# Edge-filtered tokens through windowed attention and a top-two mixture-of-experts block

A Trainium2 kernel in raw Bass, and a series of changes to it. Each change is traced through the code, then its result is given.

Each image is turned to gray, filtered by band matmuls, joined with text rows, normalised and sent through windowed attention with 16 heads, then routed to two experts per token whose tiles are computed in later loops. The first loop is a software pipeline: body `i` finishes the attention of image `i - 1`, does most of that of image `i`, prepares image `i + 1`, and does the projection of image `i - 1` and the routing of image `i - 2`. The tensor engine writes all its results to one PSUM tensor `ps`: banks 0 to 3 hold scores, 4 and 5 attention outputs, and `FB` and `FB + 1` (6 and 7) are shared by the filters, values, projection, logits and positions. The scalar and vector engines evacuate these banks, the GpSimd engine adds biases and scatters rows, and the sync engine moves data. Counting semaphores, compared in the loop with values computed from the image index, are the order between engines.

## The inputs

The reference program's inputs, by name, type and shape:

~~~text
x: float32 [16, 3, 256, 256]
txt: float32 [16, 128, 256]
L0_tok_scharr: float32 [2, 1, 3, 3]
L0_attn_qkv_w: float32 [768, 256]
L0_attn_qkv_b: float32 [768]
L0_attn_proj_w: float32 [256, 256]
L0_attn_proj_b: float32 [256]
L0_ffn_gate_w: float32 [8, 256]
L0_ffn_gate_b: float32 [8]
L0_ffn_w1: float32 [8, 256, 352]
L0_ffn_b1: float32 [8, 352]
L0_ffn_w3: float32 [8, 256, 352]
L0_ffn_b3: float32 [8, 352]
L0_ffn_w2: float32 [8, 352, 256]
L0_ffn_b2: float32 [8, 256]
L0_ffn_sw1: float32 [256, 352]
L0_ffn_sb1: float32 [352]
L0_ffn_sw3: float32 [256, 352]
L0_ffn_sb3: float32 [352]
L0_ffn_sw2: float32 [352, 256]
L0_ffn_sb2: float32 [256]
~~~

## The kernel

This version passes the check below. Parts that the changes do not touch are left out, as marked.

~~~python
from contextlib import ExitStack
import concourse.bass as bass
from concourse import mybir
F32 = mybir.dt.float32
F16 = mybir.dt.float16
U32 = mybir.dt.uint32
I32 = mybir.dt.int32
ALU = mybir.AluOpType
ACT = mybir.ActivationFunctionType
AX = mybir.AxisListType.X
P = 128
IMG = 256
C = 256
KC = C // P
HEADS, HD = 16, 16
QUADS, G = 4, 4
WINDOW = 64
SCALE = HD ** -0.5
SPAN = P + WINDOW
EPS = 1e-5
HID = 352
HC = 3
HLAST = HID - 2 * P
TW = 2 * P
GRAY_W = (0.2989, 0.587, 0.114)
FB = 6
def tile_count(tokens, experts):
    n = (2 * tokens + experts * (TW - 1)) // TW
    return n + n % 2
def head_of(q, g):
    return 8 * (q // 2) + 2 * g + q % 2
def need(eng, sem, value):
    if not (isinstance(value, int) and value <= 0):
        eng.wait_ge(sem, value)
def program(nc, x, txt, scharr, qkv_w, qkv_b, proj_w, proj_b, gate_w, gate_b, w1, b1, w3, b3, w2, b2,
            sw1, sb1, sw3, sb3, sw2, sb2, k_ident, k_shift, k_seam_sel, k_seam_part, k_mask_a, k_mask_t, k_aug_l, k_aug_c,
            k_parity, k_before, k_tri, k_ebase, k_pad, k_tile, out):
    B = x.shape[0]
    E = w1.shape[0]
    EA = E + 1
    T = (IMG + txt.shape[1]) // P
    N = T * P
    REGION = B * N + TW
    NT = tile_count(B * N, E)
    NW = KC * HID
    xs_d = nc.dram_tensor("xs_scratch", (E * REGION, C), F32, kind="Internal").ap()
    ys_d = nc.dram_tensor("ys_scratch", (NT * TW, C), F32, kind="Internal").ap()
    h1_d = nc.dram_tensor("h1_scratch", (B, P, T, C), F32, kind="Internal").ap()
    x2_d = nc.dram_tensor("x2_scratch", (B, P, 2, KC, N), F16, kind="Internal").ap()
    with ExitStack() as ctx:
        def sb(name, shape, dt=F32):
            return ctx.enter_context(nc.sbuf_tensor(name, shape, dt))
        ps = ctx.enter_context(nc.psum_tensor("ps", [P, 8, 512], F32))
# ... lines 54 to 79 left out
        w1_l = sb("w1_l", [P, EA, KC, HID], F16)
        w3_h = sb("w3_h", [P, EA, KC, HID], F16)
        w3_l = sb("w3_l", [P, EA, KC, HID], F16)
        w2_h = sb("w2_h", [P, EA, HC, C], F16)
        w2_l = sb("w2_l", [P, EA, HC, C], F16)
        with ExitStack() as pa:
            def sa(name, shape, dt=F32):
                return pa.enter_context(nc.sbuf_tensor(name, shape, dt))
            stage = sa("stage", [P, 2 * NW + HC * C])
            nat = stage[:, 0:8 * C].rearrange("p (j c) -> p j c", c=C)
            ident_h = sa("ident_h", [P, P], F16)
            mask_a = sa("mask_a", [P, HEADS, SPAN], F16)
            mask_t = sa("mask_t", [P, 512], F16)
            aug_l = sa("aug_l", [P, T, QUADS, P], F16)
            aug_c = sa("aug_c", [P, N], F16)
            parity = sa("parity", [P, 2])
            filt = sa("filt", [P, 18])
            band_h = sa("band_h", [P, 6, P], F16)
            band_l = sa("band_l", [P, 6, P], F16)
            seam_w = sa("seam_w", [P, 2, P], F16)
            seam = sa("seam", [64, IMG], F16)
            seam_part = sa("seam_part", [P, 1])
            bq4 = sa("bq4", [P, 6])
            bv = sa("bv", [P, C])
            pb = sa("pb", [P, C])
# ... lines 105 to 121 left out
            rstd = sa("rstd", [P, 2, T])
            xn1 = sa("xn1", [P, T, C])
            xT_h = sa("xT_h", [P, KC, N], F16)
            xT_l = sa("xT_l", [P, KC, N], F16)
# ... lines 126 to 167 left out
        with ExitStack() as pe_:
            def se(name, shape, dt=F32):
                return pe_.enter_context(nc.sbuf_tensor(name, shape, dt))
# ... lines 171 to 189 left out
        s = {n: ctx.enter_context(nc.semaphore(n)) for n in (
# ... lines 191 to 206 left out
        def row(v):
            return v.rearrange("(a n) -> a n", a=1)
        def rows_of(c):
            return P if c < HC - 1 else HLAST
        def bank_tiles(k):
            return ps[:, FB + k, :].rearrange("p (t d) -> p t d", t=2) if k == 0 else ps[:, FB + 1:FB + 2, 0:C]
        def shifted(line):
            return bass.AP(tensor=line.tensor, offset=line.offset, ap=[line.ap[0], [1, 3], [1, IMG]])
# ... lines 215 to 225 left out
        def after_next(i):
            return not (isinstance(i, int) and i + 2 >= B)
# ... lines 228 to 236 left out
        def in_slot(n, par):
            return 8 * n + 8 * (2 - par)
        @block.sync
        def _(sp):
# ... lines 241 to 245 left out
            for dst, src in ((ident, k_ident), (shift, k_shift), (seam_sel, k_seam_sel), (seam_part, k_seam_part), (parity, k_parity), (mask_a, k_mask_a), (mask_t, k_mask_t),
                             (aug_l, k_aug_l), (aug_c, k_aug_c)):
                sp.dma_start(dst[:], src).then_inc(s["consts"], 16)
            def load_x(n):
                need(sp, s["gray_lo"], n)
# ... lines 251 to 258 left out
            for dst, src in ((bv, row(qkv_b[2 * C:3 * C])), (pb, row(proj_b)), (sb2b, row(sb2)), (gb, row(gate_b))):
                sp.dma_start(dst[:, :], src.to_broadcast([P, src.shape[1]])).then_inc(s["consts2"], 16)
            for dst, src in ((before, k_before), (tri, k_tri), (ebase, k_ebase), (padbase, k_pad)):
                sp.dma_start(dst[:], src).then_inc(s["consts2"], 16)
            sp.wait_ge(s["pads"], 2)
            for dst, be, bs in ((rows_b1, b1, sb1), (rows_b3, b3, sb3)):
# ... lines 265 to 279 left out
            def store(n):
                need(sp, s["h1s"], n + 1)
                sp.dma_start(h1_d[n], h1[:, :, :]).then_inc(s["h1_out"], 16)
                need(sp, s["x2l"], n + 1)
                sp.dma_start(x2_d[n], x2[:, :, :, :]).then_inc(s["x2_out"], 16)
            def body(i, par, back1, back2, last):
                if not last:
                    load_txt(i + 1)
# ... lines 288 to 304 left out
            def rows(dram, r):
                return dram[bass.ds(r, TW), :].rearrange("(t p) d -> p t d", p=P)
# ... lines 307 to 312 left out
            def body_b(j, par, last):
                if not (isinstance(j, int) and j + 2 >= NT):
                    load_tile(j + 2, par, j + 1)
# ... lines 316 to 318 left out
            def load_x2(n, par):
                need(sp, s["cup"], 6 * n - 6)
                sp.dma_start(x2c[:, par], x2_d[n]).then_inc(s[f"cx{par}"], 16)
            def load_h1(n, par):
                need(sp, s["cacc"], 3 * n - 3)
                sp.dma_start(h1c[:, par], h1_d[n]).then_inc(s[f"ch{par}"], 16)
# ... lines 325 to 338 left out
        def _(pe):
# ... lines 340 to 342 left out
            def turn(slot, in_, n):
                return nc.tensor.transpose(ps[:, slot // 4, P * (slot % 4):P * (slot % 4) + n], in_, ident[0:n, 0:n])
# ... lines 345 to 356 left out
            pe.wait_ge(s["filt_done"], 1)
            pe.wait_ge(s["ident_h"], 1)
            pe.wait_ge(s["consts2"], 16 * N_CONST2)
            def conv(n, f, filters=range(2)):
                pe.wait_ge(s["gray_lo"], n + 1)
                pe.wait_ge(s["seam"], 128 * n + 128)
                for q in filters:
                    o = ps[:, FB + f, q * IMG:(q + 1) * IMG]
                    for dx in range(3):
                        i = 3 * q + dx
                        nc.tensor.matmul(o, band_h[:, i, :], gray_h[:, f, dx:dx + IMG], start=dx == 0, stop=False)
                        nc.tensor.matmul(o, band_h[:, i, :], gray_l[:, f, dx:dx + IMG], start=False, stop=False)
                        nc.tensor.matmul(o, band_l[:, i, :], gray_h[:, f, dx:dx + IMG], start=False, stop=False)
                    r = slice(32 * f, 32 * f + 12)
                    last = nc.tensor.matmul(o, seam_w[r, q, :], seam[r, :],
                                            start=False, stop=True)
                if q == 1:
                    last.then_inc(s["conv"], 1)
            def turn_rows(src, sem):
                for k in range(KC):
                    for t in range(T):
                        last = nc.tensor.transpose(ps[:, FB + k, t * P:(t + 1) * P], src[:, t, k * P:(k + 1) * P], ident[:, :])
                last.then_inc(sem, 1)
            def qk(n, c):
# ... lines 381 to 384 left out
                last.then_inc(s["qk"], 1)
            def by_rows(lh, ll, rh, rl, sem, tiles=range(T)):
                for t in tiles:
                    for k in range(KC):
                        r = slice(t * P, (t + 1) * P)
                        last = mm3(ps[:, FB + t // 2, (t % 2) * C:(t % 2 + 1) * C], lh[:, k, r], ll[:, k, r],
                                   rh[:, k], rl[:, k], k == 0, k == KC - 1)
                if t == T - 1:
                    last.then_inc(sem, 1)
            def smax(n, par, q):
                need(pe, s["exp"], 16 * n + 4 * q)
                c, pr = q // 2, q % 2
                cols = [(t, 0 if t == 0 else t * P - WINDOW, (t + 1) * P, 0 if t == 0 else P + (t - 1) * SPAN) for t in range(T)]
                for t, lo, hi, at in cols:
                    for g in range(G):
                        r = slice(32 * g, 32 * g + 32)
                        nc.tensor.matmul(ps[:, g, at:at + hi - lo], q_h[r, par, pr, c, t * P:(t + 1) * P], k_h[r, par, c, lo:hi],
                                         start=t == 0, stop=False, skip_group_check=True)
                for g in range(G):
                    for t, lo, hi, at in cols:
                        last = nc.tensor.matmul(ps[:, g, at:at + hi - lo], ident_h[:, :], mask_a[:, head_of(q, g), SPAN - hi + lo:],
                                                start=False, stop=True, skip_group_check=True)
                last.then_inc(s["smax"], 1)
            def max_turn(n, q):
                pe.wait_ge(s["mx"], 4 * n + q + 1)
                for t in range(T):
                    last = nc.tensor.transpose(ps[:, 0, t * P:(t + 1) * P], mx[:, t, :], ident[:, :])
                last.then_inc(s["mxT"], 1)
            def masks(heads):
                for g in heads:
                    nc.tensor.matmul(ps[:, g, :], ident_h[:, :], mask_t[:, :], start=True, stop=False, skip_group_check=True)
            def scores(n, par, q, j):
                c, pr = q // 2, q % 2
                w = min(SPAN, N - j * P)
                km, qn, at = slice(j * P, (j + 1) * P), slice(j * P, j * P + w), j * SPAN
                for step in range(4):
                    for g in range(G):
                        r = slice(32 * g, 32 * g + 32)
                        kk, qq = ((k_h[r, par, c, km], q_h[r, par, pr, c, qn]), (k_h[r, par, c, km], q_l[r, par, pr, c, qn]),
                                  (k_l[r, par, c, km], q_h[r, par, pr, c, qn]), (aug_l[r, j, q, :], aug_r[r, qn]))[step]
                        ins = nc.tensor.matmul(ps[:, g, at:at + w], kk, qq, start=False, stop=step == 3, skip_group_check=True)
                        if j == T - 1 and step == 3:
                            ins.then_inc(s["st"], 1)
            def masks_and_first(n, par, q):
                masks(range(1, G))
                pe.wait_ge(s["aug"], 4 * n + q + 1)
                masks(range(1))
                scores(n, par, q, 0)
            def attend(n, par, q, g, t):
                if g == 0 and t == 0:
                    need(pe, s["ao"], 4 * n + q - 1)
                if t == 0:
                    pe.wait_ge(s["exp"], 16 * n + 4 * q + g + 1)
                hh = head_of(q, g)
                o = ps[:, 4 + q % 2, (t * G + g) * (HD + 1):(t * G + g + 1) * (HD + 1)]
                last = nc.tensor.matmul(o, prob[:, q % 2, g, t * SPAN:t * SPAN + P], v_aug[:, par, t, hh, :], start=True, stop=True)
                if t > 0:
                    last = nc.tensor.matmul(o[0:WINDOW], prob[:, q % 2, g, (t - 1) * SPAN + P:t * SPAN],
                                            v_aug[:, par, t - 1, hh, :], start=False, stop=True, skip_group_check=True)
                if g == G - 1 and t == T - 1:
                    last.then_inc(s["av"], 1)
            def attend_half(n, par, q, half):
                for g in range(2 * half, 2 * half + 2):
                    for t in range(T):
                        attend(n, par, q, g, t)
# ... lines 450 to 456 left out
            def position(n):
                pe.wait_ge(s["chosen"], n + 1)
                need(pe, s["pp"], n)
                for t in range(T):
                    o = ps[:, FB + 1, N + t * E:N + (t + 1) * E]
                    nc.tensor.matmul(o, tri[:, 0, :], chosen[:, t, :], start=True, stop=False)
                    for t2 in range(t):
                        nc.tensor.matmul(o, tri[:, 1, :], chosen[:, t2, :], start=False, stop=False)
                    last = nc.tensor.matmul(o, tri[:, 1, :], counts[:, :], start=False, stop=True)
                last.then_inc(s["pos"], 1)
            def front_x(n):
                pe.wait_ge(s["xn1"], n + 1)
                turn_rows(xn1, s["xT"])
            def value(tiles):
                by_rows(xT_h, xT_l, qkvT_h[:, :, 2 * C:], qkvT_l[:, :, 2 * C:], s["vps"], tiles)
            def tail_logits(n):
                pe.wait_ge(s["x2l"], n + 1)
                gate(n)
            conv(0, 0)
            conv(0, 1)
            pe.wait_ge(s["absd"], 2)
            front_x(0)
# ... lines 479 to 486 left out
            def body(i, par, back1, back2, last):
                smax(i, par, 0)
                if back1:
                    attend_half(i - 1, 1 - par, 3, 0)
                pe.wait_ge(s["k_lo"], 2 * i + 2)
                pe.wait_ge(s["q_ev"], 2 * i + 2)
                if back2:
                    tail_logits(i - 2)
                value(range(2))
                max_turn(i, 0)
                masks_and_first(i, par, 0)
                value(range(2, T))
                scores(i, par, 0, 1)
                scores(i, par, 0, 2)
                pe.wait_ge(s["vaug"], 2 * i + 2)
                if back2:
                    pe.wait_ge(s["lgs"], i - 1)
                if not last:
                    conv(i + 1, 0)
                    conv(i + 1, 1, (0,))
                if back1:
                    attend_half(i - 1, 1 - par, 3, 1)
                smax(i, par, 1)
                attend_half(i, par, 0, 0)
                if not last:
                    conv(i + 1, 1, (1,))
                max_turn(i, 1)
                masks_and_first(i, par, 1)
                if not last:
                    pe.wait_ge(s["absd"], 2 * i + 4)
                if back2:
                    position(i - 2)
                if back1:
                    pe.wait_ge(s["ao"], 4 * i)
                    turn_rows(ao, s["aoT"])
                scores(i, par, 1, 1)
                scores(i, par, 1, 2)
                if back2:
                    pe.wait_ge(s["pp"], i - 1)
                if back1:
                    pe.wait_ge(s["aol"], i)
                    by_rows(aoT_h, aoT_l, projT_h, projT_l, s["pj"])
                attend_half(i, par, 0, 1)
                pe.wait_ge(s["q_lo"], 4 * i + 4)
                smax(i, par, 2)
                attend_half(i, par, 1, 0)
                if back1:
                    pe.wait_ge(s["h1"], 2 * i)
                if not last:
                    front_x(i + 1)
                max_turn(i, 2)
                masks_and_first(i, par, 2)
                if not last:
                    pe.wait_ge(s["xTl"], i + 2)
                    qk(i + 1, 2)
                scores(i, par, 2, 1)
                scores(i, par, 2, 2)
                if not last:
                    qk(i + 1, 0)
                attend_half(i, par, 1, 1)
                smax(i, par, 3)
# ... lines 548 to 551 left out
                if back1:
                    pe.wait_ge(s["xn2"], i)
                    turn_rows(xn2[:, 1 - par], s["xT2"])
                max_turn(i, 3)
                masks_and_first(i, par, 3)
# ... lines 557 to 573 left out
            pe.wait_ge(s["ao"], 4 * B)
            pe.wait_ge(s["pp"], B - 1)
            turn_rows(ao, s["aoT"])
            pe.wait_ge(s["aol"], B)
            by_rows(aoT_h, aoT_l, projT_h, projT_l, s["pj"])
            pe.wait_ge(s["h1"], 2 * B)
            pe.wait_ge(s["xn2"], B)
            turn_rows(xn2[:, (B - 1) % 2], s["xT2"])
            tail_logits(B - 1)
            pe.wait_ge(s["lgs"], B)
            position(B - 1)
            pe.wait_ge(s["pp"], B)
            nc.tensor.matmul(ps[:, 0, 0:E], tri[:, 1, :], counts[:, :], start=True, stop=True).then_inc(s["total"], 1)
            pe.wait_ge(s["tab"], 1)
            pe.wait_ge(s["w_lo"], 4 * EA)
# ... lines 589 to 613 left out
            def expert(j):
                return pe.value_load(tile_tab[0:1, 0, bass.ds(j, 1)], min_val=0, max_val=E - 1)
            NB = dict(prod="prod", up="up", yps="yps")
# ... lines 617 to 637 left out
            NC = dict(prod="cprod", up="cup", yps="cyps")
# ... lines 639 to 655 left out
        def _(act):
            act.wait_ge(s["consts"], 16 * N_CONST)
            act.wait_ge(s["ones"], 1)
            nc.scalar.copy(ident_h[:, :], ident[:, :]).then_inc(s["ident_h"], 1)
            act.wait_ge(s["setup_t"], 1)
            for j in range(8):
# ... lines 662 to 671 left out
            def edge_abs(n, f):
                act.wait_ge(s["conv"], 2 * n + f + 1)
                need(act, s["edge"], 2 * n + f)
                nc.scalar.activation(ab[:, :, :], ps[:, FB + f, :].rearrange("p (q w) -> p q w", q=2), ACT.Abs, scale=0.5).then_inc(s["absd"], 1)
            def root(n, k):
                act.wait_ge(s["var1" if k == 0 else "var2"], n + 1)
                nc.scalar.activation(std[:, k, :], mv[:, k, :, 1], ACT.Sqrt, bias=eps[:, :]).then_inc(s["std1" if k == 0 else "std2"], 1)
            def xt_high(n):
                act.wait_ge(s["xT"], n + 1)
                need(act, s["vps"], n)
                nc.scalar.copy(xT_h[:, :, :], ps[:, FB:FB + 2, 0:N]).then_inc(s["xTh"], 1)
# ... lines 683 to 692 left out
            def softmax_exp(n, q):
                for g in range(G):
                    act.wait_ge(s["st"], 16 * n + 4 * q + g + 1)
                    if g == 0:
                        need(act, s["av"], 4 * n + q - 1)
                    nc.scalar.activation(prob[:, q % 2, g, :], ps[:, g, :], ACT.Exp).then_inc(s["exp"], 1)
            def ao_high(n):
                act.wait_ge(s["aoT"], n + 1)
                nc.scalar.copy(aoT_h[:, :, :], ps[:, FB:FB + 2, 0:N]).then_inc(s["aoh"], 1)
# ... lines 702 to 705 left out
            def gate_exp(n):
                act.wait_ge(s["lgs"], n + 1)
                nc.scalar.activation(rex[:, :, :], lgs[:, :, :], ACT.Exp).then_inc(s["rexp"], 1)
            def gray_high(n):
                act.wait_ge(s["gray"], n + 1)
                need(act, s["conv"], 2 * n)
                need(act, s["seam"], 128 * n)
                nc.scalar.copy(gray_h[:, :, 1:IMG + 1], gray).then_inc(s["gray_hi"], 1)
            gray_high(0)
            edge_abs(0, 0)
            edge_abs(0, 1)
            root(0, 0)
            gray_high(1)
            xt_high(0)
            qk_out(0, 0, 0)
            q_high(0, 0, 0)
            def body(i, par, back1, back2, last):
                qk_out(i, par, 1)
                q_high(i, par, 1)
                if back2:
                    gate_exp(i - 2)
                softmax_exp(i, 0)
                if not last:
                    edge_abs(i + 1, 0)
                    edge_abs(i + 1, 1)
                if back1:
                    ao_high(i - 1)
                if not last:
                    root(i + 1, 0)
                softmax_exp(i, 1)
                if not last:
                    xt_high(i + 1)
                if back1:
                    root(i - 1, 1)
                softmax_exp(i, 2)
                if not last:
                    qk_out(i + 1, 1 - par, 0)
                    q_high(i + 1, 1 - par, 0)
                if back1:
                    x2_high(i - 1)
                softmax_exp(i, 3)
# ... lines 747 to 750 left out
            ao_high(B - 1)
            root(B - 1, 1)
            x2_high(B - 1)
            gate_exp(B - 1)
# ... lines 755 to 781 left out
            def expert(n):
                return act.value_load(tile_tab[0:1, 0, bass.ds(n, 1)], min_val=0, max_val=E - 1)
            def one_tile(n, par, e, next_high=None):
                nc.scalar.activation(one_a[:, :], zero[:, :], ACT.Silu)
                up_all(n, par, e, TW, "", next_high)
# ... lines 787 to 801 left out
        def _(dve):
# ... lines 803 to 852 left out
            def to_gray(n):
                dve.wait_ge(s["x_in"], 32 * n + 32)
                need(dve, s["gray_lo"], n)
                g = gray
                nc.vector.tensor_scalar(g, g, GRAY_W[0], None, ALU.mult).then_inc(s["gsum"], 1)
                dve.wait_ge(s["gsum"], 2 * n + 1)
                nc.vector.scalar_tensor_tensor(g, xin[:, :, 1], GRAY_W[1], g, ALU.mult, ALU.add).then_inc(s["gsum"], 1)
                dve.wait_ge(s["gsum"], 2 * n + 2)
                nc.vector.scalar_tensor_tensor(g, xin[:, :, 2], GRAY_W[2], g, ALU.mult, ALU.add).then_inc(s["gray"], 1)
            def edge_sum(n, f):
                dve.wait_ge(s["absd"], 2 * n + f + 1)
                if f == 0:
                    need(dve, s["hp"], n)
                nc.vector.tensor_tensor(h[:, f, :], ab[:, 0, :], ab[:, 1, :], ALU.add).then_inc(s["edge"], 1)
            def norm(n, k, src, dst, done):
                tag = str(k + 1)
                need(dve, s["var" + tag], n)
                for t in range(T):
                    ins = nc.vector.bn_stats(stats[:, k, t, :], src[:, t, :])
                ins.then_inc(s["stat" + tag], 1)
                dve.wait_ge(s["stat" + tag], n + 1)
                nc.vector.memset(one_v[:, :], 1.0)
                for t in range(T):
                    ins = nc.vector.bn_aggr(mv[:, k, t, :], stats[:, k, t, :])
                ins.then_inc(s["var" + tag], 1)
                dve.wait_ge(s["std" + tag], n + 1)
                nc.vector.reciprocal(rstd[:, k, :], std[:, k, :]).then_inc(s["rst" + tag], 1)
                dve.wait_ge(s["rst" + tag], n + 1)
                for t in range(T):
                    ins = nc.vector.tensor_scalar(dst[:, t, :], src[:, t, :], mv[:, k, t, 0:1], rstd[:, k, t:t + 1], ALU.subtract, ALU.mult)
                ins.then_inc(done, 1)
            def norm1(n):
                dve.wait_ge(s["edge"], 2 * n + 2)
                dve.wait_ge(s["txt_in"], 16 * n + 16)
                need(dve, s["xT"], n)
                norm(n, 0, h, xn1, s["xn1"])
            def xt_low(n):
                dve.wait_ge(s["xTh"], n + 1)
                nc.vector.tensor_tensor(xT_l[:, :, :], ps[:, FB:FB + 2, 0:N], xT_h[:, :, :], ALU.subtract).then_inc(s["xTl"], 1)
            def v_out(n, par):
                dve.wait_ge(s["vps"], n + 1)
                for k, (t0, t1) in enumerate(((0, 2), (2, T))):
                    nc.vector.tensor_tensor(v_aug[:, par, t0:t1, :, 0:HD], bank_tiles(k).rearrange("p t (h d) -> p t h d", h=HEADS),
                                            bv[:, :].rearrange("p (a h d) -> p a h d", a=1, h=HEADS).to_broadcast([P, t1 - t0, HEADS, HD]),
                                            ALU.add).then_inc(s["vaug"], 1)
            def q_low(n, par, c):
                dve.wait_ge(s["q_hi"], 4 * n + 2 * c + 2)
                for pr in range(2):
                    nc.vector.scalar_tensor_tensor(q_l[:, par, pr, c], qs[:, :], parity[:, pr:pr + 1], q_h[:, par, pr, c],
                                                   ALU.mult, ALU.subtract).then_inc(s["q_lo"], 1)
            def k_low(n, par, c):
                dve.wait_ge(s["k_hi"], 2 * n + c + 1)
                nc.vector.scalar_tensor_tensor(k_l[:, par, c, :], ps[:, FB, 0:N], bq4[:, 2 + c:3 + c], k_h[:, par, c, :],
                                               ALU.add, ALU.subtract).then_inc(s["k_lo"], 1)
            def row_max(n, q):
                dve.wait_ge(s["smax"], 4 * n + q + 1)
                need(dve, s["mxT"], 4 * n + q)
                for t in range(T):
                    at, w = (0, P) if t == 0 else (P + (t - 1) * SPAN, SPAN)
                    ins = nc.vector.tensor_reduce(mx[:, t, :].rearrange("p (g r) -> p g r", g=G)[:, :, 0], ps[:, 0:G, at:at + w], AX, ALU.max)
                ins.then_inc(s["mx"], 1)
            def augment(n, q):
                dve.wait_ge(s["mxT"], 4 * n + q + 1)
                need(dve, s["st"], 16 * n + 4 * q)
                nc.vector.tensor_tensor(aug_r[:, :], aug_c[:, :], ps[:, 0, 0:N], ALU.subtract).then_inc(s["aug"], 1)
            def normalise(n, q):
                dve.wait_ge(s["av"], 4 * n + q + 1)
                need(dve, s["aoT"], n)
                need(dve, s["ao"], 4 * n + q)
                o = ps[:, 4 + q % 2, 0:T * G * (HD + 1)].rearrange("p (t g d) -> p t g d", t=T, g=G)
                nc.vector.reciprocal(rs[:, :, :], o[:, :, :, HD]).then_inc(s["rs"], 1)
                dve.wait_ge(s["rs"], 4 * n + q + 1)
                dst = ao[:, :, :].rearrange("p t (c g r d) -> p c r t g d", c=2, g=G, r=2)[:, q // 2, q % 2]
                nc.vector.tensor_tensor(dst, o[:, :, :, 0:HD],
                                        rs[:, :, :].rearrange("p t (g a) -> p t g a", a=1).to_broadcast([P, T, G, HD]),
                                        ALU.mult).then_inc(s["ao"], 1)
            def ao_low(n):
                dve.wait_ge(s["aoh"], n + 1)
                nc.vector.tensor_tensor(aoT_l[:, :, :], ps[:, FB:FB + 2, 0:N], aoT_h[:, :, :], ALU.subtract).then_inc(s["aol"], 1)
            def residual(n, par):
                dve.wait_ge(s["pj"], n + 1)
                dve.wait_ge(s["hp"], n + 1)
                need(dve, s["h1_out"], 16 * n)
                for k, (t0, t1) in enumerate(((0, 2), (2, T))):
                    nc.vector.tensor_tensor(h1[:, t0:t1, :], bank_tiles(k), hp[:, par, t0:t1, :], ALU.add).then_inc(s["h1"], 1)
            def norm2(n, par):
                dve.wait_ge(s["h1"], 2 * n + 2)
                need(dve, s["scat"], 96 * n - 96)
                norm(n, 1, h1, xn2[:, par], s["xn2"])
            def x2_low(n):
                dve.wait_ge(s["x2h"], n + 1)
                nc.vector.tensor_tensor(x2[:, 1], ps[:, FB:FB + 2, 0:N], x2[:, 0], ALU.subtract).then_inc(s["x2l"], 1)
            RT = 12
            def per_tile(v, k):
                return v.rearrange("p (t a) -> p t a", a=1).to_broadcast([P, T, k])
            def route(n):
                k = [0]
                def then(ins):
                    k[0] += 1
                    ins.then_inc(s["rt"], 1)
                    dve.wait_ge(s["rt"], RT * n + k[0])
                dve.wait_ge(s["lg"], n + 1)
                lg = ps[:, FB + 1, C:C + T * E].rearrange("p (t e) -> p t e", t=T)
                then(nc.vector.tensor_reduce(rmax[:, :], lg, AX, ALU.max))
                nc.vector.tensor_tensor(lgs[:, :, :], lg, per_tile(rmax[:, :], E), ALU.subtract).then_inc(s["lgs"], 1)
                dve.wait_ge(s["rexp"], n + 1)
                then(nc.vector.tensor_reduce(rsum[:, :], rex[:, :, :], AX, ALU.add))
                then(nc.vector.reciprocal(rinv[:, :], rsum[:, :]))
                then(nc.vector.tensor_tensor(score[:, :, :], rex[:, :, :], per_tile(rinv[:, :], E), ALU.mult))
                then(nc.vector.tensor_tensor(biased[:, :, :], score[:, :, :], gb[:, :].rearrange("p (a e) -> p a e", a=1).to_broadcast([P, T, E]), ALU.add))
                for t in range(T):
                    bi = biased[:, t, :]
                    other = bi.rearrange("p (a e) -> p a e", a=1).to_broadcast([P, E, E])
                    own = bi.rearrange("p (e a) -> p e a", a=1).to_broadcast([P, E, E])
                    nc.vector.tensor_tensor(cmp1[:, t], other, own, ALU.is_gt)
                    ins = nc.vector.tensor_tensor(cmp2[:, t], other, own, ALU.is_equal)
                then(ins)
                then(nc.vector.tensor_tensor(cmp2[:, :, :, :], cmp2[:, :, :, :],
                                             before[:, :, :].rearrange("p (a e) f -> p a e f", a=1).to_broadcast([P, T, E, E]), ALU.mult))
                then(nc.vector.tensor_tensor(cmp1[:, :, :, :], cmp1[:, :, :, :], cmp2[:, :, :, :], ALU.add))
                then(nc.vector.tensor_reduce(rank[:, :, :], cmp1[:, :, :, :], AX, ALU.add))
                nc.vector.tensor_scalar(chosen[:, :, :], rank[:, :, :], 1.5, None, ALU.is_lt).then_inc(s["chosen"], 1)
                nc.vector.tensor_scalar(pick[:, :, 0, :], rank[:, :, :], 0.0, None, ALU.is_equal)
                then(nc.vector.tensor_scalar(pick[:, :, 1, :], rank[:, :, :], 1.0, None, ALU.is_equal))
                nc.vector.tensor_tensor(pickw[:, :, 0, :], pick[:, :, 0, :], score[:, :, :], ALU.mult)
                then(nc.vector.tensor_tensor(pickw[:, :, 1, :], pick[:, :, 1, :], score[:, :, :], ALU.mult))
                then(nc.vector.tensor_reduce(wts[:, bass.ds(n * T, T), :] if not isinstance(n, int) else wts[:, n * T:(n + 1) * T, :],
                                             pickw[:, :, :, :], AX, ALU.add))
                assert k[0] == RT
            PP = 4
            def places(n):
                k = [0]
                def then(ins):
                    k[0] += 1
                    ins.then_inc(s["idx"], 1)
                    dve.wait_ge(s["idx"], (PP + 1) * n + k[0])
                dve.wait_ge(s["pos"], n + 1)
                then(nc.vector.tensor_tensor(slot[:, :, :], ps[:, FB + 1, N:N + T * E].rearrange("p (t e) -> p t e", t=T),
                                             ebase[:, :].rearrange("p (a e) -> p a e", a=1).to_broadcast([P, T, E]), ALU.add))
                nc.vector.tensor_tensor(pickw[:, :, 0, :], pick[:, :, 0, :], slot[:, :, :], ALU.mult)
                nc.vector.tensor_tensor(pickw[:, :, 1, :], pick[:, :, 1, :], slot[:, :, :], ALU.mult)
                then(nc.vector.tensor_reduce(chosen_n[:, :], chosen[:, :, :].rearrange("p t e -> p e t"), AX, ALU.add))
                nc.vector.tensor_tensor(counts[:, :], counts[:, :], chosen_n[:, :], ALU.add).then_inc(s["pp"], 1)
                then(nc.vector.tensor_reduce(slot_f[:, :, :], pickw[:, :, :, :], AX, ALU.add))
                need(dve, s["scat"], 96 * n)
                then(nc.vector.tensor_copy(place[:, bass.ds(n * T, T), :] if not isinstance(n, int) else place[:, n * T:(n + 1) * T, :],
                                           slot_f[:, :, :]))
                nc.vector.tensor_copy(idx[:, :, :], slot_f[:, :, :]).then_inc(s["idx"], 1)
                assert k[0] == PP
            to_gray(0)
            edge_sum(0, 0)
            edge_sum(0, 1)
            norm1(0)
            to_gray(1)
            xt_low(0)
            k_low(0, 0, 0)
            q_low(0, 0, 0)
            def body(i, par, back1, back2, last):
                k_low(i, par, 1)
                if back1:
                    normalise(i - 1, 2)
                row_max(i, 0)
                augment(i, 0)
                v_out(i, par)
                if back2:
                    route(i - 2)
                q_low(i, par, 1)
                if not last:
                    edge_sum(i + 1, 0)
                if back1:
                    normalise(i - 1, 3)
                row_max(i, 1)
                augment(i, 1)
                if not last:
                    edge_sum(i + 1, 1)
                if back1:
                    ao_low(i - 1)
                if back2:
                    places(i - 2)
                if not last:
                    norm1(i + 1)
                if back1:
                    residual(i - 1, 1 - par)
                normalise(i, 0)
                row_max(i, 2)
                augment(i, 2)
                if not last:
                    xt_low(i + 1)
                if back1:
                    norm2(i - 1, 1 - par)
                if not last:
                    k_low(i + 1, 1 - par, 0)
                normalise(i, 1)
# ... lines 1046 to 1049 left out
                if not last:
                    q_low(i + 1, 1 - par, 0)
                if after_next(i):
                    to_gray(i + 2)
# ... lines 1054 to 1124 left out
            def expert(j):
                return dve.value_load(tile_tab[0:1, 0, bass.ds(j, 1)], min_val=0, max_val=E - 1)
# ... lines 1127 to 1183 left out
        def _(pool):
# ... lines 1185 to 1196 left out
            def shared_bias(n):
                pool.wait_ge(s["xn2"], n + 1)
                nc.gpsimd.tensor_tensor(h1[:, :, :], h1[:, :, :], sb2b[:, :].rearrange("p (a c) -> p a c", a=1).to_broadcast([P, T, C]),
                                        ALU.add).then_inc(s["h1s"], 1)
# ... lines 1201 to 1203 left out
            def scatter(n, par):
                pool.wait_ge(s["idx"], (PP_ + 1) * (n + 1))
                gate()
                for t in range(T):
                    for k in range(2):
                        nc.gpsimd.indirect_dma_start(out=xs_d, out_offset=bass.IndirectOffsetOnAxis(ap=idx[:, t, k:k + 1], axis=0),
                                                     in_=xn2[:, par, t, :], in_offset=None).then_inc(s["scat"], 16)
            def weights_in(e, nth):
                if not (isinstance(nth, int) and nth == 0):
# ... lines 1213 to 1216 left out
                for dst, src in ((d[:, 0:NW].rearrange("p (k n) -> p k n", k=KC), a1.rearrange("(k p) n -> p k n", p=P)),
                                 (d[:, NW:2 * NW].rearrange("p (k n) -> p k n", k=KC), a3.rearrange("(k p) n -> p k n", p=P)),
                                 (d[:, 2 * NW:2 * NW + 2 * C].rearrange("p (k n) -> p k n", k=2), a2[0:2 * P].rearrange("(k p) n -> p k n", p=P)),
                                 (d[0:HLAST, 2 * NW + 2 * C:2 * NW + 3 * C], a2[2 * P:])):
                    pool.dma_start(dst, src).then_inc(s["w_in"], 16)
            def weights_split(e, nth):
                at = slice(e, e + 1) if isinstance(e, int) else bass.ds(e, 1)
# ... lines 1224 to 1233 left out
                for hi, lo, src in parts:
                    nc.gpsimd.tensor_copy(hi.rearrange("p a n -> p (a n)"), src).then_inc(s["w_hi"], 1)
                pool.wait_ge(s["w_hi"], len(parts) * (nth + 1))
                gate()
# ... lines 1238 to 1240 left out
            PP_ = 4
            def body(i, par, back1, back2, last, e):
                if back2:
                    scatter(i - 2, par)
# ... lines 1245 to 1287 left out
            def gather(n, par):
# ... lines 1289 to 1292 left out
                for t in range(T):
                    for k in range(2):
                        nc.gpsimd.indirect_dma_start(out=yg[:, par, t, k, :], out_offset=None, in_=ys_d,
                                                     in_offset=bass.IndirectOffsetOnAxis(ap=idxc[:, par, t, k:k + 1], axis=0)
                                                     ).then_inc(s[f"g{par}"], 16)
            gather(0, 0)
# ... lines 1299 to 1302 left out
_INS = ['x', 'txt', 'L0_tok_scharr', 'L0_attn_qkv_w', 'L0_attn_qkv_b', 'L0_attn_proj_w', 'L0_attn_proj_b',
        'L0_ffn_gate_w', 'L0_ffn_gate_b', 'L0_ffn_w1', 'L0_ffn_b1', 'L0_ffn_w3', 'L0_ffn_b3', 'L0_ffn_w2', 'L0_ffn_b2',
        'L0_ffn_sw1', 'L0_ffn_sb1', 'L0_ffn_sw3', 'L0_ffn_sb3', 'L0_ffn_sw2', 'L0_ffn_sb2']
def shape_constants(B, T, E):
    import numpy as np
    heads, window, p = HEADS, WINDOW, P
    i = np.arange(p)
    eye = np.eye(p, dtype=np.float32)
    shift = np.zeros((p, 3, p), np.float32)
    for dy in range(3):
        shift[:, dy, :] = (i[:, None] == i[None, :] + dy - 1)
    seam_sel = np.zeros((p, 6, p), np.float32)
    seam_part = np.zeros((p, 1), np.float32)
    for f in range(2):
        for a in range(2):
            for b in range(2):
                for dx in range(3):
                    seam_sel[32 * f + 6 * a + 3 * b + dx, 3 * f + dx, 0 if f else p - 1] = 1
                    seam_part[32 * f + 6 * a + 3 * b + dx, 0] = b
    base = 2.0 ** (-2.0 ** (-(np.log2(heads) - 3)))
    slopes = (np.float64(base) ** np.arange(1, heads + 1, dtype=np.float32)).astype(np.float32).astype(np.float64)
    off = -30000.0
    n, m = i[:, None], np.arange(-window, p)[None, :]
    ok = (m <= n) & (n - m < window)
    mask_a = np.where(ok[:, None, :], slopes[None, :, None] * (m - n)[:, None, :], off).astype(np.float16)
    m, n = i[:, None], np.arange(p + window)[None, :]
    mask_t = np.where((m <= n) & (n - m < window), 0.0, off).astype(np.float16)
    mask_t = np.concatenate([mask_t[:, :min(SPAN, T * p - j * p)] for j in range(T)], axis=1)
    def parts(v):
        out = []
        for _ in range(3):
            a = v.astype(np.float16)
            out.append(a)
            v = v - a.astype(np.float64)
        return out
    aug_l = np.zeros((p, T, QUADS, p), np.float16)
    aug_c = np.zeros((p, T * p), np.float16)
    for g in range(G):
        r = 32 * g
        aug_c[r + 1:r + 4] = 1
        aug_c[r + 4:r + 7] = np.arange(T * p)
        for q in range(QUADS):
            sl = slopes[head_of(q, g)]
            aug_l[r, :, q, :] = 1
            for t in range(T):
                for j, a in enumerate(parts(sl * (t * p + i))):
                    aug_l[r + 1 + j, t, q] = a
                for j, a in enumerate(parts(-sl * np.ones(1))):
                    aug_l[r + 4 + j, t, q] = a
    par = ((i[:, None] // HD) % 2 == np.arange(2)[None, :]).astype(np.float32)
    before = np.broadcast_to((np.arange(E)[None, :] < np.arange(E)[:, None]).astype(np.float32), (p, E, E)).copy()
    tri = np.ones((p, 2, p), np.float16)
    tri[:, 0, :] = i[:, None] < i[None, :]
    region = B * T * p + TW
    ebase = np.broadcast_to(np.arange(E, dtype=np.float32) * region, (p, E)).copy()
    pad = (ebase[:, None, :] + i[:, None, None] + p * np.arange(2)[None, :, None]).astype(np.float32)
    nt = tile_count(B * T * p, E)
    tile = np.broadcast_to(np.arange(nt, dtype=np.float32)[None, :, None], (1, nt, E)).copy()
    return [("ident", eye), ("shift", shift), ("seam_sel", seam_sel), ("seam_part", seam_part), ("mask_a", mask_a), ("mask_t", mask_t), ("aug_l", aug_l),
            ("aug_c", aug_c), ("parity", par), ("before", before), ("tri", tri), ("ebase", ebase), ("pad", pad), ("tile", tile)]
def kernel(**inputs):
# ... lines 1364 to 1372 left out
    for name, a in items:
        arrays[f"in_{name}_dram"] = a
        args.append(nc.dram_tensor(f"in_{name}_dram", a.shape, _mybir.dt.from_np(a.dtype), kind="ExternalInput").ap())
    args.append(nc.dram_tensor("out_dram", (B, rows, C), _mybir.dt.float32, kind="ExternalOutput").ap())
# ... lines 1377 to 1380 left out
~~~

## The check

Each version is built for the chip and then run in the instruction-level simulator with its race detector on. The run must end, and the outputs must be finite and agree with the reference within bounds. A version can fail by a data race (a PSUM bank conflict among them), a semaphore race, a deadlock, NaN or inf, wrong values, a read of memory that it has not written, or a refusal by the build. The simulator fills memory that was never written with NaN and refuses most reads of bytes that still belong to an earlier tile.

## Change 1, to the kernel above

~~~diff
--- before.py
+++ after.py
@@ -89,7 +89,7 @@
             nat = stage[:, 0:8 * C].rearrange("p (j c) -> p j c", c=C)
             ident_h = sa("ident_h", [P, P], F16)
             mask_a = sa("mask_a", [P, HEADS, SPAN], F16)
-            mask_t = sa("mask_t", [P, 512], F16)
+            mask_t = sa("mask_t", [P, SPAN], F16)
             aug_l = sa("aug_l", [P, T, QUADS, P], F16)
             aug_c = sa("aug_c", [P, N], F16)
             parity = sa("parity", [P, 2])
@@ -410,10 +410,15 @@
                 for t in range(T):
                     last = nc.tensor.transpose(ps[:, 0, t * P:(t + 1) * P], mx[:, t, :], ident[:, :])
                 last.then_inc(s["mxT"], 1)
-            def masks(heads):
+            def masks(heads, tiles):
                 for g in heads:
-                    nc.tensor.matmul(ps[:, g, :], ident_h[:, :], mask_t[:, :], start=True, stop=False, skip_group_check=True)
+                    for j in tiles:
+                        w = min(SPAN, N - j * P)
+                        nc.tensor.matmul(ps[:, g, j * SPAN:j * SPAN + w], ident_h[:, :], mask_t[:, 0:w], start=j == 0, stop=False,
+                                         skip_group_check=True)
             def scores(n, par, q, j):
+                if 0 < j < T - 1:
+                    masks(range(G), (j,))
                 c, pr = q // 2, q % 2
                 w = min(SPAN, N - j * P)
                 km, qn, at = slice(j * P, (j + 1) * P), slice(j * P, j * P + w), j * SPAN
@@ -426,9 +431,9 @@
                         if j == T - 1 and step == 3:
                             ins.then_inc(s["st"], 1)
             def masks_and_first(n, par, q):
-                masks(range(1, G))
+                masks(range(1, G), (0, T - 1))
                 pe.wait_ge(s["aug"], 4 * n + q + 1)
-                masks(range(1))
+                masks(range(1), (0, T - 1))
                 scores(n, par, q, 0)
             def attend(n, par, q, g, t):
                 if g == 0 and t == 0:
@@ -728,10 +733,10 @@
                 if not last:
                     edge_abs(i + 1, 0)
                     edge_abs(i + 1, 1)
+                if not last:
+                    root(i + 1, 0)
                 if back1:
                     ao_high(i - 1)
-                if not last:
-                    root(i + 1, 0)
                 softmax_exp(i, 1)
                 if not last:
                     xt_high(i + 1)
@@ -864,7 +869,7 @@
                 if f == 0:
                     need(dve, s["hp"], n)
                 nc.vector.tensor_tensor(h[:, f, :], ab[:, 0, :], ab[:, 1, :], ALU.add).then_inc(s["edge"], 1)
-            def norm(n, k, src, dst, done):
+            def norm_stats(n, k, src):
                 tag = str(k + 1)
                 need(dve, s["var" + tag], n)
                 for t in range(T):
@@ -875,17 +880,21 @@
                 for t in range(T):
                     ins = nc.vector.bn_aggr(mv[:, k, t, :], stats[:, k, t, :])
                 ins.then_inc(s["var" + tag], 1)
+            def norm_rows(n, k, src, dst, done):
+                tag = str(k + 1)
                 dve.wait_ge(s["std" + tag], n + 1)
                 nc.vector.reciprocal(rstd[:, k, :], std[:, k, :]).then_inc(s["rst" + tag], 1)
                 dve.wait_ge(s["rst" + tag], n + 1)
                 for t in range(T):
                     ins = nc.vector.tensor_scalar(dst[:, t, :], src[:, t, :], mv[:, k, t, 0:1], rstd[:, k, t:t + 1], ALU.subtract, ALU.mult)
                 ins.then_inc(done, 1)
-            def norm1(n):
+            def norm1_stats(n):
                 dve.wait_ge(s["edge"], 2 * n + 2)
                 dve.wait_ge(s["txt_in"], 16 * n + 16)
+                norm_stats(n, 0, h)
+            def norm1_rows(n):
                 need(dve, s["xT"], n)
-                norm(n, 0, h, xn1, s["xn1"])
+                norm_rows(n, 0, h, xn1, s["xn1"])
             def xt_low(n):
                 dve.wait_ge(s["xTh"], n + 1)
                 nc.vector.tensor_tensor(xT_l[:, :, :], ps[:, FB:FB + 2, 0:N], xT_h[:, :, :], ALU.subtract).then_inc(s["xTl"], 1)
@@ -938,7 +947,8 @@
             def norm2(n, par):
                 dve.wait_ge(s["h1"], 2 * n + 2)
                 need(dve, s["scat"], 96 * n - 96)
-                norm(n, 1, h1, xn2[:, par], s["xn2"])
+                norm_stats(n, 1, h1)
+                norm_rows(n, 1, h1, xn2[:, par], s["xn2"])
             def x2_low(n):
                 dve.wait_ge(s["x2h"], n + 1)
                 nc.vector.tensor_tensor(x2[:, 1], ps[:, FB:FB + 2, 0:N], x2[:, 0], ALU.subtract).then_inc(s["x2l"], 1)
@@ -1002,7 +1012,8 @@
             to_gray(0)
             edge_sum(0, 0)
             edge_sum(0, 1)
-            norm1(0)
+            norm1_stats(0)
+            norm1_rows(0)
             to_gray(1)
             xt_low(0)
             k_low(0, 0, 0)
@@ -1014,9 +1025,9 @@
                 row_max(i, 0)
                 augment(i, 0)
                 v_out(i, par)
+                q_low(i, par, 1)
                 if back2:
                     route(i - 2)
-                q_low(i, par, 1)
                 if not last:
                     edge_sum(i + 1, 0)
                 if back1:
@@ -1025,12 +1036,13 @@
                 augment(i, 1)
                 if not last:
                     edge_sum(i + 1, 1)
+                    norm1_stats(i + 1)
                 if back1:
                     ao_low(i - 1)
                 if back2:
                     places(i - 2)
                 if not last:
-                    norm1(i + 1)
+                    norm1_rows(i + 1)
                 if back1:
                     residual(i - 1, 1 - par)
                 normalise(i, 0)
@@ -1327,7 +1339,6 @@
     mask_a = np.where(ok[:, None, :], slopes[None, :, None] * (m - n)[:, None, :], off).astype(np.float16)
     m, n = i[:, None], np.arange(p + window)[None, :]
     mask_t = np.where((m <= n) & (n - m < window), 0.0, off).astype(np.float16)
-    mask_t = np.concatenate([mask_t[:, :min(SPAN, T * p - j * p)] for j in range(T)], axis=1)
     def parts(v):
         out = []
         for _ in range(3):
~~~

The change shortens `mask_t` to `SPAN` columns with one mask matmul per key tile, splits `norm` into `norm_stats` and `norm_rows`, and reorders `root`, `q_low` and the statistics. Two things are to be checked: whether each tile's mask lands on clear `has_written` bits before its scores accumulate, and whether the new orders of `root`, `ao_high`, `norm1_stats` and `ao_low` leave every wait satisfiable.

In `masks`, tile 0 is issued with `start=j == 0` true and tile `T - 1` with it false. T is 3, since the old `mask_t` held 192 + 192 + 128 columns, so the tiles begin at columns 0, 192 and 384. The Trainium skill's page on PSUM says that a starting matmul clears the bits of its whole 2 KiB bank and that a later one overwrites where a bit is clear. Tile 2 thus overwrites. `scores(n, par, q, 0)` touches columns 0 to 191 only, so tile 1, masked inside `scores`, overwrites too before its scores add.

On the scalar engine `root(i + 1, 0)` now precedes `ao_high(i - 1)`. It waits for `var1`, raised by `norm1_stats(i + 1)`, which stands before `ao_low(i - 1)`, the call that waits for `aoh`. `norm1_stats` needs `edge` at `2 * i + 4`, from `edge_sum(i + 1, 1)`, fed by the `edge_abs` queued ahead of `root`. `ao_high` then needs `aoT` from `turn_rows(ao, s["aoT"])`, and `norm1_rows` needs `std1` from that `root`. No circle closes.

Verdict: it passes the check.

Result: the version passed the check.

## Change 2, to the kernel above

~~~diff
--- before.py
+++ after.py
@@ -89,7 +89,7 @@
             nat = stage[:, 0:8 * C].rearrange("p (j c) -> p j c", c=C)
             ident_h = sa("ident_h", [P, P], F16)
             mask_a = sa("mask_a", [P, HEADS, SPAN], F16)
-            mask_t = sa("mask_t", [P, 512], F16)
+            mask_t = sa("mask_t", [P, SPAN], F16)
             aug_l = sa("aug_l", [P, T, QUADS, P], F16)
             aug_c = sa("aug_c", [P, N], F16)
             parity = sa("parity", [P, 2])
@@ -410,10 +410,15 @@
                 for t in range(T):
                     last = nc.tensor.transpose(ps[:, 0, t * P:(t + 1) * P], mx[:, t, :], ident[:, :])
                 last.then_inc(s["mxT"], 1)
-            def masks(heads):
+            def masks(heads, tiles):
                 for g in heads:
-                    nc.tensor.matmul(ps[:, g, :], ident_h[:, :], mask_t[:, :], start=True, stop=False, skip_group_check=True)
+                    for j in tiles:
+                        w = min(SPAN, N - j * P)
+                        nc.tensor.matmul(ps[:, g, j * SPAN:j * SPAN + w], ident_h[:, :], mask_t[:, 0:w], start=j == 0, stop=False,
+                                         skip_group_check=True)
             def scores(n, par, q, j):
+                if 0 < j < T - 1:
+                    masks(range(G), (j,))
                 c, pr = q // 2, q % 2
                 w = min(SPAN, N - j * P)
                 km, qn, at = slice(j * P, (j + 1) * P), slice(j * P, j * P + w), j * SPAN
@@ -426,9 +431,9 @@
                         if j == T - 1 and step == 3:
                             ins.then_inc(s["st"], 1)
             def masks_and_first(n, par, q):
-                masks(range(1, G))
+                masks(range(1, G), (0, T - 1))
                 pe.wait_ge(s["aug"], 4 * n + q + 1)
-                masks(range(1))
+                masks(range(1), (0, T - 1))
                 scores(n, par, q, 0)
             def attend(n, par, q, g, t):
                 if g == 0 and t == 0:
@@ -499,10 +504,11 @@
                 scores(i, par, 0, 1)
                 scores(i, par, 0, 2)
                 pe.wait_ge(s["vaug"], 2 * i + 2)
+                if not last:
+                    conv(i + 1, 0)
                 if back2:
                     pe.wait_ge(s["lgs"], i - 1)
                 if not last:
-                    conv(i + 1, 0)
                     conv(i + 1, 1, (0,))
                 if back1:
                     attend_half(i - 1, 1 - par, 3, 1)
@@ -532,6 +538,8 @@
                 attend_half(i, par, 1, 0)
                 if back1:
                     pe.wait_ge(s["h1"], 2 * i)
+                if back2:
+                    pe.wait_ge(s["pp"], i - 1)
                 if not last:
                     front_x(i + 1)
                 max_turn(i, 2)
@@ -1014,9 +1022,9 @@
                 row_max(i, 0)
                 augment(i, 0)
                 v_out(i, par)
+                q_low(i, par, 1)
                 if back2:
                     route(i - 2)
-                q_low(i, par, 1)
                 if not last:
                     edge_sum(i + 1, 0)
                 if back1:
@@ -1027,10 +1035,10 @@
                     edge_sum(i + 1, 1)
                 if back1:
                     ao_low(i - 1)
+                if not last:
+                    norm1(i + 1)
                 if back2:
                     places(i - 2)
-                if not last:
-                    norm1(i + 1)
                 if back1:
                     residual(i - 1, 1 - par)
                 normalise(i, 0)
@@ -1327,7 +1335,6 @@
     mask_a = np.where(ok[:, None, :], slopes[None, :, None] * (m - n)[:, None, :], off).astype(np.float16)
     m, n = i[:, None], np.arange(p + window)[None, :]
     mask_t = np.where((m <= n) & (n - m < window), 0.0, off).astype(np.float16)
-    mask_t = np.concatenate([mask_t[:, :min(SPAN, T * p - j * p)] for j in range(T)], axis=1)
     def parts(v):
         out = []
         for _ in range(3):
~~~

The change issues the key masks per tile from a `SPAN`-wide `mask_t`, moves `conv(i + 1, 0)`, `q_low` and `norm1` earlier, and adds a second wait on `pp` before `front_x`. Two things are to be checked: whether each tile's mask overwrites old `ps` contents before its scores add, and whether `places` after `norm1` can still raise `pp` while `by_rows` waits for it.

`masks` issues tile 0 with the start flag, which clears the `has_written` bits of the whole bank of head `g`. The three tiles occupy columns 0 to 191, 192 to 383 and 384 to 511. Tile 2's mask carries no flag and finds clear bits, so it overwrites. `scores(n, par, q, 0)` sets bits in columns 0 to 191 only, so tile 1's mask, issued inside `scores`, overwrites as well. Each tile's scores then add to a fresh mask.

The vector engine runs `ao_low(i - 1)`, `norm1(i + 1)`, `places(i - 2)`. `ao_low` needs `aoh` from `ao_high`, which needs `aoT`; `turn_rows(ao, s["aoT"])` is issued before the first wait on `pp`. `norm1` needs `xT` at `i + 1`, from `front_x(i)`, and `std1` from `root(i + 1, 0)`, queued right after `ao_high`. `places` needs `pos`, from `position(i - 2)`, also issued earlier. `pp` therefore reaches `i - 1` without later tensor work, `by_rows` enters bank 7 after the positions are read, and the second wait asks for the same count. `conv(i + 1, 0)`, behind the wait on `vaug`, writes bank 6, while `route` reads bank 7.

Verdict: it passes the check.

Result: the version passed the check.

## Change 3, on top of change 1

~~~diff
--- before.py
+++ after.py
@@ -504,10 +504,11 @@
                 scores(i, par, 0, 1)
                 scores(i, par, 0, 2)
                 pe.wait_ge(s["vaug"], 2 * i + 2)
+                if not last:
+                    conv(i + 1, 0)
                 if back2:
                     pe.wait_ge(s["lgs"], i - 1)
                 if not last:
-                    conv(i + 1, 0)
                     conv(i + 1, 1, (0,))
                 if back1:
                     attend_half(i - 1, 1 - par, 3, 1)
~~~

The change issues `conv(i + 1, 0)` before the wait on `lgs`, leaving `conv(i + 1, 1, (0,))` behind it. Two things are to be checked: whether the wait on `vaug` alone frees everything that `conv(i + 1, 0)` overwrites in `ps`, and whether the logits that `route` reads lie outside the bank written before the `lgs` wait.

`conv(i + 1, 0)` writes bank `FB`, columns 0 to 511. `value` filled that bank before, and `v_out` reads it through `bank_tiles(0)` and bank `FB + 1` through `bank_tiles(1)`, raising `vaug` once per read. Two per image make `2 * i + 2` the count after image `i`, so both reads are complete when the wait passes. The older read of bank `FB` by `k_low(i, par, 1)` is covered by the wait for `k_lo` at `2 * i + 2`, ahead of `value`. The bank is free.

`route(i - 2)` reads `ps[:, FB + 1, C:C + T * E]` in the `rmax` reduction and in the subtraction, and the subtraction raises `lgs`, once per image, so image `i - 2` makes it `i - 1`. With `f` equal to 0, `conv` stays out of that bank; `conv(i + 1, 1, (0,))` enters it behind the `lgs` wait.

The waits on `gray_lo` and `seam` now precede the one on `lgs`. `lgs` rests on `tail_logits(i - 2)`, issued earlier, and no tensor work stood between these waits before, so no circle arises.

Verdict: it passes the check.

Result: the version passed the check.

## Change 4, on top of change 2

~~~diff
--- before.py
+++ after.py
@@ -89,7 +89,7 @@
             nat = stage[:, 0:8 * C].rearrange("p (j c) -> p j c", c=C)
             ident_h = sa("ident_h", [P, P], F16)
             mask_a = sa("mask_a", [P, HEADS, SPAN], F16)
-            mask_t = sa("mask_t", [P, SPAN], F16)
+            mask_t = sa("mask_t", [P, 512], F16)
             aug_l = sa("aug_l", [P, T, QUADS, P], F16)
             aug_c = sa("aug_c", [P, N], F16)
             parity = sa("parity", [P, 2])
@@ -504,11 +504,10 @@
                 scores(i, par, 0, 1)
                 scores(i, par, 0, 2)
                 pe.wait_ge(s["vaug"], 2 * i + 2)
-                if not last:
-                    conv(i + 1, 0)
                 if back2:
                     pe.wait_ge(s["lgs"], i - 1)
                 if not last:
+                    conv(i + 1, 0)
                     conv(i + 1, 1, (0,))
                 if back1:
                     attend_half(i - 1, 1 - par, 3, 1)
@@ -538,8 +537,6 @@
                 attend_half(i, par, 1, 0)
                 if back1:
                     pe.wait_ge(s["h1"], 2 * i)
-                if back2:
-                    pe.wait_ge(s["pp"], i - 1)
                 if not last:
                     front_x(i + 1)
                 max_turn(i, 2)
@@ -1022,9 +1019,9 @@
                 row_max(i, 0)
                 augment(i, 0)
                 v_out(i, par)
-                q_low(i, par, 1)
                 if back2:
                     route(i - 2)
+                q_low(i, par, 1)
                 if not last:
                     edge_sum(i + 1, 0)
                 if back1:
@@ -1035,10 +1032,10 @@
                     edge_sum(i + 1, 1)
                 if back1:
                     ao_low(i - 1)
-                if not last:
-                    norm1(i + 1)
                 if back2:
                     places(i - 2)
+                if not last:
+                    norm1(i + 1)
                 if back1:
                     residual(i - 1, 1 - par)
                 normalise(i, 0)
@@ -1335,6 +1332,7 @@
     mask_a = np.where(ok[:, None, :], slopes[None, :, None] * (m - n)[:, None, :], off).astype(np.float16)
     m, n = i[:, None], np.arange(p + window)[None, :]
     mask_t = np.where((m <= n) & (n - m < window), 0.0, off).astype(np.float16)
+    mask_t = np.concatenate([mask_t[:, :min(SPAN, T * p - j * p)] for j in range(T)], axis=1)
     def parts(v):
         out = []
         for _ in range(3):
~~~

The change restores the 512-column `mask_t` and the earlier places of `conv(i + 1, 0)`, `q_low` and `norm1`, drops the wait on `pp` before `front_x`, and keeps the per-tile `masks`. Two things are to be checked: whether `mask_t[:, 0:w]` holds the right mask for every tile in the concatenated layout, and whether the remaining wait on `pp` covers every later write to bank `FB + 1`.

`np.concatenate` joins the blocks `mask_t[:, :min(SPAN, T * p - j * p)]`, of 192, 192 and 128 columns for T equal to 3. Every block is a prefix of the same 192-column mask, and the first block is that mask whole. `masks` reads `mask_t[:, 0:w]` with `w` 192, 192 and 128, so each tile gets its own block's values from the first one. The host array has 512 columns, as the restored `[P, 512]` buffer does. Tile 0's start flag clears the bank's bits, so the other two masks overwrite.

`places(i - 2)` reads the positions in bank 7 and raises `pp` four instructions later, once per call, so images 0 to `i - 2` give `i - 1`. The wait for that count stands before `by_rows`, and `front_x(i + 1)` follows it on the same queue, so both write bank 7 after the read. `turn_rows(ao, s["aoT"])`, issued before the wait, also writes bank 7; there `ao_low`, ahead of `places`, waits for `aoh`, which `ao_high` raises after `aoT`. Every write is ordered against the read.

Verdict: it passes the check.

Result: the version passed the check.
